# A change to a kernel

A Trainium2 kernel in raw Bass. Each change is traced through the code before it is run; then its result is given, and at the end why.

## The inputs

From the reference program:

~~~python
kernel_name = 'mk_gnn_resnorm_d4_gnn_r32_0ad430'
~~~

The reference program's inputs, by name, type and shape:

~~~text
x: float32 [3125, 128]
src: int32 [53125]
dst: int32 [53125]
edge_attr_20: float32 [53125, 20]
edge_attr_64: float32 [53125, 64]
edge_weight: float32 [53125]
L0_gnn_eps: float32 [4]
L0_gnn_W1: float32 [4, 32, 128]
L0_gnn_b1: float32 [4, 32]
L0_gnn_g1: float32 [4, 32]
L0_gnn_bt1: float32 [4, 32]
L0_gnn_W2: float32 [4, 32, 32]
L0_gnn_b2: float32 [4, 32]
L0_gnn_g2: float32 [4, 32]
L0_gnn_bt2: float32 [4, 32]
L0_gnn_W3: float32 [4, 128, 32]
L0_gnn_b3: float32 [4, 128]
L1_gnn_W1: float32 [128, 320]
L1_gnn_b1: float32 [128]
L1_gnn_W2: float32 [128, 128]
L1_gnn_b2: float32 [128]
L1_gnn_U1: float32 [128, 256]
L1_gnn_c1: float32 [128]
L1_gnn_U2: float32 [128, 128]
L1_gnn_c2: float32 [128]
L2_gnn_W1: float32 [3, 128, 256]
L2_gnn_W2: float32 [3, 256, 128]
L2_gnn_gamma: float32 [3, 256]
L2_gnn_beta: float32 [3, 256]
L2_gnn_t: float32 [3]
L3_gnn_W_in: float32 [128, 128]
L3_gnn_b_in: float32 [128]
L3_gnn_W_f: float32 [128, 20]
L3_gnn_b_f: float32 [128]
L3_gnn_W_out: float32 [128, 128]
L3_gnn_b_out: float32 [128]
~~~

## The kernel

This version passes the check below. Parts that the changes do not touch are left out, as marked.

~~~python
import numpy as np
import concourse.bass as bass
import concourse.mybir as mybir
from contextlib import ExitStack
F32, BF16, F16 = mybir.dt.float32, mybir.dt.bfloat16, mybir.dt.float16
I32, I16 = mybir.dt.int32, mybir.dt.int16
ALU = mybir.AluOpType
ACT = mybir.ActivationFunctionType
AX = mybir.AxisListType
N = 3125
E = 53125
D = 128
P = 125
NT = N // P
NC = E // P
CR = 85
CJ = NC // CR
UH = 3
US = 2 * UH
STEPS = (NC + US - 1) // US
WN = 20
NW = (N + WN - 1) // WN
F = 4
WG = 4
NG = (NW + WG - 1) // WG
WCOLS = NT * WN
WBASE = 512
NKEY = NW + NT
SC = 4
# ... lines 30 to 37 left out
ROW = 24
# ... lines 39 to 44 left out
REACH = 70.0
LOG2 = float(np.log(2.0))
EW, PAIR = 128, 2
PAIRS = -(-E // (PAIR * EW))
TP = PAIRS // 2
# ... lines 50 to 56 stand in the diff
assert STEPS < 256
class Steps:
    def __init__(self, eng, sem, base=0, apart=False):
        self.eng, self.sem, self.base, self.n, self.apart = eng, sem, base, 0, apart
    def __call__(self, ins):
        self.n += 1
        ins.then_inc(self.sem, 1)
        self.eng.wait_ge(self.sem, self.base + self.n)
        if self.apart:
            self.eng.nop(nofuse=True)
class Words:
    def __init__(self, region, at=0, end=None):
        self.region, self.at, self.end = region, at, end or region.shape[1]
    def __call__(self, rows, cols, dt=F32):
        words = cols if dt in (F32, I32) else (cols + 1) // 2
        ap = self.region[:, self.at:self.at + words]
        self.at += words
        assert self.at <= self.end, (self.at, self.end)
        return (ap if dt == F32 else ap.bitcast(dt))[0:rows, 0:cols]
def build(nc, a, out):
    ctx = ExitStack()
    with ctx, nc.allow_non_contiguous_dma(reason="small columns"):
# ... lines 79 to 88 left out
        adj_all = ctx.enter_context(nc.sbuf_tensor("adj", [P, NT * N + WN - 5], F16))
        adj = adj_all[:, 0:NT * N].rearrange("p (s n) -> p s n", n=N)
        work = ctx.enter_context(nc.sbuf_tensor("work", [128, 4 * N], F32))
        small = ctx.enter_context(nc.sbuf_tensor("small", [128, 1256], F32))
        ranges = ctx.enter_context(nc.sbuf_tensor("ranges", [1, RW], I32))
        ident = ctx.enter_context(nc.sbuf_tensor("ident", [128, 128], F32))
        pay = ctx.enter_context(nc.sbuf_tensor("pay", [P, 2 * SC * ROW], F32))
        ps = ctx.enter_context(nc.psum_tensor("ps", [128, 8, 512], F32))
# ... lines 97 to 101 left out
        places = nc.dram_tensor("places", (P, NC), I32, kind="Internal").ap()
        over_d = nc.dram_tensor("over_d", (NC,), I32, kind="Internal").ap()
        x_kept = nc.dram_tensor("x_kept", (D, N), F32, kind="Internal").ap()
        G = dict(nc=nc, a=a, out=out, sem=sem, adj=adj, adj_all=adj_all, over_d=over_d, adj_words=adj_all[:, :].bitcast(F32), work=work, small=small,
# ... lines 106 to 108 left out
        keep = dict(key_v=index(P, F * NW), low_v=index(P, F * NW), key_c=index(P, NC + 1), low_c=index(P, NC + 1),
                    over_n=index(1, 1, I32), over=index(1, NC, I32), place_i=index(P, NC, I32))
# ... lines 111 to 121 left out
def load_range(nc, eng, ranges, row, w, steps, size):
    word = eng.value_load(ranges[0:1, bass.ds(w + NT * row, 1)], min_val=0, max_val=(NC << 8) + steps)
    return nc.s_assert_within(word >> 8, 0, NC), nc.s_assert_within(word & 255, 1, steps)
class Passed:
    def __init__(self, nc, eng, steps):
        self.nc, self.eng, self.top = nc, eng, NT * steps
# ... lines 128 to 130 left out
        return self.nc.s_assert_within(self.eng.snap(self.register, min_val=1, max_val=self.top), 1, self.top)
    def add(self, steps):
        self.eng.reg_add(self.register, self.register, steps)
# ... lines 134 to 136 left out
def prepare(G, keep):
    nc, a, sem, work, ranges, ident, ps = (G[k] for k in ("nc", "a", "sem", "work", "ranges", "ident", "ps"))
# ... lines 139 to 148 left out
    place, earlier, chosen, hot = ([o_(P, n, dt) for _ in range(2)] for n, dt in (
# ... lines 150 to 160 left out
    table, tmp, first, steps_n = w_(1, RW), w_(1, NT), w_(1, NT), w_(1, NT)
    NB = NT + NT % 2
    bin_id, bins = w_(P, NB), w_(1, NB + 1)
    before, rest = w_(P, P, BF16), w_(P, P, BF16)
    ident16 = ident[:, :].bitcast(BF16).rearrange("p (c t) -> p c t", t=2)[0:CR, 0:CR, 1]
    s_rows, s_load, s_const, s_v = sem("rows_loaded"), sem("sources_loaded"), sem("constants_ready"), sem("vector_step")
    s_keys, s_keym, s_hot, s_rank = sem("keys_ready"), sem("keys_reduced"), sem("bin_hot"), sem("bin_ranked")
# ... lines 168 to 172 left out
    HALF = F * NW // 2
    with nc.Block() as block:
# ... lines 175 to 183 left out
        def _(eng):
            imprecise = dict(allow_small_or_imprecise_dtypes=True)
            step = Steps(eng, s_p)
            for out, size in ((lo, 0), (up, 1)):
                eng.iota(out[:, 0:NW], pattern=[[WN, NW]], base=WN * size, channel_multiplier=0,
                         **imprecise).then_inc(s_const, 1)
                eng.iota(out[:, NW:NKEY], pattern=[[P, NT]], base=P * size, channel_multiplier=0,
                         **imprecise).then_inc(s_const, 1)
            eng.iota(chunk_id, pattern=[[1, CJ]], base=1, channel_multiplier=CJ, **imprecise).then_inc(s_const, 1)
            eng.iota(bin_id, pattern=[[1, NB]], base=0, channel_multiplier=0, **imprecise).then_inc(s_const, 1)
            eng.iota(base_w, pattern=[[WBASE, NW]], base=0, channel_multiplier=0, **imprecise).then_inc(s_const, 1)
            eng.iota(win_id, pattern=[[1, NW + 1]], base=0, channel_multiplier=0, **imprecise).then_inc(s_const, 1)
            eng.memset(ident[:, :], 0.0)
            eng.memset(rest, 1.0).then_inc(s_const, 1)
            step(eng.memset(before, 1.0))
            eng.affine_select(out=ident[:, :], in_=ident[:, :], compare_op=ALU.not_equal, fill=1.0, base=0,
                              pattern=[[-1, 128]], channel_multiplier=1).then_inc(s_const, 1)
            eng.affine_select(out=before, in_=before, compare_op=ALU.is_gt, fill=0.0, base=0,
                              pattern=[[1, P]], channel_multiplier=-1)
            eng.affine_select(out=rest, in_=rest, compare_op=ALU.is_ge, fill=0.0, base=0,
                              pattern=[[-1, P]], channel_multiplier=1).then_inc(s_const, 1)
# ... lines 205 to 228 left out
        def _(eng):
            eng.wait_ge(s_const, 11)
# ... lines 231 to 238 left out
            for b, h in MOVES:
                for j in range(CJ):
                    at = (CJ - 1 - j) * NW + h * HALF
# ... lines 242 to 246 left out
            for s in (s_placed, s_bin):
                for _ in range(2):
                    eng.nop(nofuse=True).then_inc(s, 1)
            with eng.Fori(0, NB // 2) as i:
                for k in range(2):
                    eng.wait_ge(s_hot, i * 2 + k + 1)
                    eng.matmul(ps[0:P, 2 * k, 0:NC], before, hot[k], start=True, stop=True)
                    eng.matmul(ps[0:P, 2 * k + 1, 1:NC + 1], rest, hot[k], start=True, stop=True).then_inc(s_rank, 1)
        @block.vector
        def _(eng):
# ... lines 257 to 266 left out
            eng.wait_ge(s_const, 11)
# ... lines 268 to 284 left out
            eng.scalar_tensor_tensor(low16, tile, -float(P), src_r, ALU.mult, ALU.add).then_inc(s_parts, 1)
# ... lines 286 to 310 left out
            eng.scalar_tensor_tensor(over_i, of_win, float(NW - 1), of_chunk, ALU.min, ALU.add).then_inc(s_over, 1)
# ... lines 312 to 343 left out
            def hots(k, h):
                eng.tensor_scalar(hot[k], hi, bin_id[:, bass.ds(h, 1)], None, ALU.is_equal).then_inc(s_hot, 1)
# ... lines 346 to 377 left out
def adjacency(G, keep):
    nc, sem, work, ps, adj_all, adj, places, over_d = (
        G[k] for k in ("nc", "sem", "work", "ps", "adj_all", "adj", "places", "over_d"))
# ... lines 381 to 388 left out
    s_const, s_code, s_used, s_kept = sem("constants_ready"), sem("hots_ready"), sem("hots_used"), sem("window_kept")
    s_over, s_x, s_sum, s_added = sem("list_loaded"), sem("listed_hot"), sem("listed_summed"), sem("listed_added")
    s_place = sem("places_saved")
# ... lines 392 to 400 left out
    with nc.Block() as block:
# ... lines 402 to 407 left out
        def _(eng):
            imprecise = dict(allow_small_or_imprecise_dtypes=True)
# ... lines 410 to 414 left out
        def _(eng):
            eng.wait_ge(s_const, 4)
            def body(g, parity, n):
                for k in range(n):
                    eng.wait_ge(s_used, g * GV + k * F + F)
                    at = low3[:, :, bass.ds(g * WG + k, 1)]
                    eng.tensor_tensor(lows[k].rearrange("p (v c) -> p v c", c=P),
                                      low_iota.unsqueeze(1).to_broadcast([P, F, P]), at.to_broadcast([P, F, P]),
                                      ALU.is_equal)
                    for v in range(F):
                        at = bass.ds(g * WG + (k + v * NW), 1)
                        eng.tensor_scalar(ring[k][v], code, key_v[:, at], None, ALU.is_equal).then_inc(s_code, 1)
# ... lines 427 to 429 left out
            count = listed(eng)
            with eng.Fori(0, count) as i:
                word = eng.value_load(over[0:1, bass.ds(i, 1)], min_val=0, max_val=(NC << 8) + NW - 1)
                c, w = nc.s_assert_within(word >> 8, 0, NC), nc.s_assert_within(word & 255, 0, NW - 1)
                eng.tensor_scalar(low_x, code[:, 0:P], low_c[:, bass.ds(c, 1)], None, ALU.is_equal)
                eng.tensor_scalar(code_x, code, base_w[:, bass.ds(w, 1)], key_c[:, bass.ds(c, 1)],
                                  ALU.add, ALU.is_equal).then_inc(s_x, 1)
                eng.wait_ge(s_sum, i + 1)
                eng.nop(nofuse=True)
                total = ps[0:P, 0, 0:WCOLS].rearrange("p (s c) -> p s c", c=WN)
                at = adj_all[:, bass.ds(w * WN, NT * N - N)].rearrange("p (s n) -> p s n", n=N)[:, :, 0:WN]
                last = adj_all[:, bass.ds(w * WN + (NT * N - N), WN)]
                eng.tensor_tensor(at, at, total[:, 0:NT - 1, :], ALU.add)
                eng.tensor_tensor(last, last, total[:, NT - 1, :], ALU.add).then_inc(s_added, 1)
# ... lines 444 to 446 left out
        def _(eng):
            for _ in range(2 * WG):
                eng.nop(nofuse=True).then_inc(s_kept, 1)
            def body(g, parity, n):
                for k in range(n):
                    eng.wait_ge(s_used, g * GV + k * F + F + GV)
                    w = g * WG + k
                    cols = min(WN, N - w * WN) if isinstance(w, int) else WN
                    out = adj[:, :, w * WN:w * WN + cols] if isinstance(w, int) else adj[:, :, bass.ds(w * WN, cols)]
                    eng.activation(out, ps[0:P, parity * WG + k, 0:WCOLS].rearrange("p (s c) -> p s c", c=WN)[:, :, 0:cols],
                                   ACT.Copy).then_inc(s_kept, 1)
            groups(eng, body)
        @block.tensor
        def _(eng):
            for _ in range(GV):
                eng.nop(nofuse=True).then_inc(s_used, 1)
            def body(g, parity, n):
                for k in range(n):
                    eng.wait_ge(s_kept, g * WG + k + 1)
                    for v in range(F):
                        eng.wait_ge(s_code, g * GV + k * F + v + 1)
                        eng.matmul(ps[0:P, parity * WG + k, 0:WCOLS], lows[k][:, v * P:(v + 1) * P], ring[k][v],
                                   start=v == 0, stop=v == F - 1).then_inc(s_used, 1)
            groups(eng, body)
            eng.wait_ge(s_x, 1)
            count = listed(eng)
# ... lines 473 to 475 left out
def gin(G):
    nc, a, sem, small, ident, ps, adj, T = (G[k] for k in ("nc", "a", "sem", "small", "ident", "ps", "adj", "T"))
    s_ = Words(small)
# ... lines 479 to 486 left out
    YW = 3 * GH + 2
    y_ = Words(T[3])
    parts = y_(P, NT * YW, BF16).rearrange("p (s c) -> p s c", c=YW)
    rest = y_(P, NT * GH).rearrange("p (s c) -> p s c", c=GH)
    X, S, zb, h = T[1], T[2], T[3][0:GH, :], T[2][0:GH, :]
# ... lines 492 to 500 left out
    with nc.Block() as block:
# ... lines 502 to 510 left out
        def _(eng):
# ... lines 512 to 522 left out
            first = once.n
            PER = 12
            with eng.Fori(0, GL) as l:
# ... lines 526 to 534 left out
                eng.memset(parts[:, :, 3 * GH:YW], 1.0).then_inc(s_wl, 1)
                for b, s0, s1 in halves:
# ... lines 537 to 540 left out
                    eng.tensor_tensor(parts[:, s0:s1, 2 * GH:3 * GH], rest[:, s0:s1, :],
                                      parts[:, s0:s1, GH:2 * GH], ALU.subtract).then_inc(s_parts, 1)
# ... lines 543 to 546 left out
                for n in range(2):
# ... lines 548 to 557 left out
                    eng.tensor_tensor(shift, vl[:, 3 * n + 2:3 * n + 3], tmp, ALU.subtract).then_inc(s_aff[n], 1)
# ... lines 559 to 595 left out
        def _(eng):
            eng.wait_ge(s_merge, 1)
            with eng.Fori(0, GL) as l:
# ... lines 599 to 628 left out
                for j, c0, cw in PIECES:
                    eng.wait_ge(s_h[0], l * NP + j + 1)
                    eng.nop(nofuse=True)
# ... lines 632 to 635 left out
def layernorm(G, save_degree=False):
    nc, sem, small, ident, ps, T, deg_row = (G[k] for k in ("nc", "sem", "small", "ident", "ps", "T", "deg_row"))
    s_ = Words(small)
    ones, epsc, inv = s_(D, D), s_(D, 1), s_(P, NT)
    groups = [(g, range(4 * g, min(NT, 4 * g + 4))) for g in range((NT + 3) // 4)]
    z, d, sq = T[1], T[2], T[3]
    s_const, s_z, s_mean, s_d, s_sq = (sem(n) for n in ("constants_ready", "residual_added", "mean_ready",
# ... lines 643 to 645 left out
    with nc.Block() as block:
# ... lines 647 to 652 left out
        def _(eng):
            eng.memset(epsc, EPS_LN)
            eng.memset(ones, 1.0 / D).then_inc(s_const, 1)
# ... lines 656 to 659 left out
            for j, c0, cw in PIECES:
                eng.wait_ge(s_mean, j + 1)
                eng.tensor_tensor(d[:, c0:c0 + cw], z[:, c0:c0 + cw], ps[:, j, 0:cw], ALU.subtract).then_inc(s_d, 1)
            eng.wait_ge(s_sd, 1)
            eng.reciprocal(inv, inv).then_inc(s_inv, 1)
            for g, tiles in groups:
                c0, c1 = tiles[0] * P, (tiles[-1] + 1) * P
                eng.wait_ge(s_spread, g + 1)
                eng.tensor_tensor(T[0][:, c0:c1], d[:, c0:c1], ps[:, g, 0:c1 - c0], ALU.mult)
        @block.tensor
        def _(eng):
            eng.wait_ge(s_const, 1)
# ... lines 672 to 680 left out
            for g, tiles in groups:
                for i, s in enumerate(tiles):
                    ins = eng.matmul(ps[:, g, i * P:(i + 1) * P], inv[:, s:s + 1].to_broadcast([P, D]),
# ... lines 684 to 686 left out
        def _(eng):
# ... lines 688 to 690 left out
            eng.wait_ge(s_const, 1)
            eng.wait_ge(s_var, 1)
            eng.activation(inv, ps[0:P, 7, 0:NT], ACT.Sqrt, bias=epsc[0:P, :]).then_inc(s_sd, 1)
def edge_mlp(G):
    nc, a, sem, work, small, ident, ps, T, p_rows, deg_row, x_kept, pay = (
        G[k] for k in ("nc", "a", "sem", "work", "small", "ident", "ps", "T", "p_rows", "deg_row", "x_kept", "pay"))
    x = T[0]
    groups = [(g, range(4 * g, min(NT, 4 * g + 4))) for g in reversed(range((NT + 3) // 4))]
    quads = [(g, range(4 * g, min(MT, 4 * g + 4))) for g in reversed(range((MT + 3) // 4))]
    NGR, NQ = len(groups), len(quads)
    l_ = Words(work)
# ... lines 702 to 708 stand in the diff
    qw3 = qw.rearrange("p (w c) -> p w c", c=D)
    R = work[:, R_AT:4 * N]
    stage = {g: work[0:P, R_AT + 512 * g:R_AT + 512 * g + len(t) * D] for g, t in groups[1:]}
    stage[NGR - 1] = pay[0:P, 0:D]
    HELD = 8
    h_ = Words(work, QW_AT + 2 * D, QW_AT + HELD * D)
    passed = h_(TP, 2 * VISITS, BF16)
    s_ = Words(small)
    src_i = s_(EW, PAIR * PAIRS, I32)
    hot_all = s_(EW, 2 * PAIR * MW)
    hot = [hot_all[:, b * PAIR * MW:(b + 1) * PAIR * MW] for b in range(2)]
    wa, b1 = hot_all[:, 0:D], hot_all[0:MW, 0:D]
    wb = hot_all[:, D:2 * D]
    iota_v = s_(TP, VISITS)
# ... lines 723 to 735 stand in the diff
        "constants_ready", "places_ready", "tile_cleared", "w1e_loaded", "late_w1e_loaded"))
    s_rows, s_p, s_prow, s_qrow, s_q = (sem(n) for n in (
        "p_product", "p_read_out", "p_rows_written", "q_product", "q_read_out"))
    s_t, s_pass, s_count, s_tab, s_f, s_clear = (sem(n) for n in (
        "table_step", "passed_ready", "passed_counted", "visits_ready", "targets_ready", "sums_cleared"))
    s_km = [sem(f"edges_loaded_{b}") for b in range(KB)]
    s_g = [sem(f"rows_gathered_{b}") for b in range(RING)]
# ... lines 743 to 760 stand in the diff
            e3 = a["dst_all"][0:PAIR * EW * PAIRS].rearrange("(g e) -> g e", e=PAIR * EW)[:, PAIR * EW - 1:PAIR * EW]
            eng.dma_start(last, e3.rearrange("(p j) e -> p (j e)", j=2)).then_inc(s_last, 16)
            eng.dma_start(done, e3.rearrange("g e -> e g")).then_inc(s_last, 16)
            eng.dma_start(wa, a["mlp_w1a"]).then_inc(s_w, 16)
# ... lines 765 to 767 left out
            eng.dma_start(b1, a["mlp_b1"].rearrange("(o c) -> o c", o=1).to_broadcast([MW, D])).then_inc(s_b1, 16)
# ... lines 769 to 773 left out
            eng.wait_ge(s_qrow, NQ)
            eng.wait_ge(s_kept, 16)
            eng.dma_start(dst_f.bitcast(I32), a["dst_cols_all"]).then_inc(s_dst, 16)
            eng.wait_ge(s_count, 1)
# ... lines 778 to 806 stand in the diff
            for g in range(PAIRS + LAG):
# ... lines 808 to 814 stand in the diff
                        c = g * PAIR + k
                        eng.indirect_dma_start(gathered[:, at:at + D], None, p_rows[:, :],
                                               bass.IndirectOffsetOnAxis(ap=src_i[:, c:c + 1], axis=0)
                                               ).then_inc(s_g[g % RING], 16)
                if g >= LAG:
                    eng.wait_ge(s_g[(g - LAG) % RING], 16 * PAIR * ((g - LAG) // RING + 1))
                    eng.nop(nofuse=True).then_inc(s_gd, 1)
        @block.vector
        def _(eng):
            step = Steps(eng, s_t)
            def tiles_of(out):
# ... lines 826 to 832 stand in the diff
            for j in range(2):
                ins = eng.tensor_scalar(passed[:, j * VISITS:(j + 1) * VISITS], iota_v, last_f[:, j:j + 1], None,
                                        ALU.is_gt)
            ins.then_inc(s_pass, 1)
            step(eng.tensor_copy(done_f, done))
            tiles_of(done_f)
# ... lines 839 to 846 stand in the diff
                w0, n_w, tall = tiles[0], len(tiles), min(MW, N - tiles[0] * MW)
                eng.wait_ge(s_qrow, n + 1)
                if w0 == 0:
                    eng.wait_ge(s_kept, 16)
                eng.tensor_tensor(qw3[0:tall, w0:w0 + n_w, :],
                                  ps[0:tall, 4 + g % 4, 0:n_w * D].rearrange("p (s c) -> p s c", c=D),
                                  b1[0:tall, :].unsqueeze(1).to_broadcast([tall, n_w, D]), ALU.add).then_inc(s_q, 1)
            eng.wait_ge(s_dst, 16)
# ... lines 855 to 915 stand in the diff
            eng.dma_start(qw3[FE:128, HELD:MT, :],
                          a["mlp_w1e"].unsqueeze(1).to_broadcast([FE, MT - HELD, D])).then_inc(s_w1e, 16)
# ... lines 918 to 929 stand in the diff
            for n, (g, tiles) in enumerate(groups):
                if n >= 4:
                    eng.wait_ge(s_p, n - 3)
                for i, s in enumerate(tiles):
                    ins = eng.matmul(ps[0:P, g % 4, i * D:(i + 1) * D], x[:, s * P:(s + 1) * P], wa, start=True, stop=True)
                ins.then_inc(s_rows, 1)
            for n, (g, tiles) in enumerate(quads):
                if n >= 4:
                    eng.wait_ge(s_q, n - 3)
                if n == 3:
                    eng.wait_ge(s_p, NGR)
                    eng.wait_ge(s_pass, 1)
                    for j in range(2):
                        tall = TP - j
                        ins = eng.matmul(PASSED, one16[0:tall, :], passed[0:tall, j * VISITS:(j + 1) * VISITS],
                                         start=j == 0, stop=j == 1)
                    ins.then_inc(s_count, 1)
                for i, w in enumerate(tiles):
                    tall = min(MW, N - w * MW)
# ... lines 949 to 988 stand in the diff
    deg, agg, out = T[1][0:1, :], T[1], T[1]
    s_load, s_back, s_m, s_mo = (sem(n) for n in ("weights_loaded", "x_back", "messages_ready", "messages_read_out"))
    s_u, s_uo, s_o = sem("hidden_ready"), sem("hidden_read_out"), sem("update_ready")
    with nc.Block() as block:
# ... lines 993 to 1001 left out
        def _(eng):
            eng.wait_ge(s_load, 128)
            for j, c0, cw in PIECES:
                eng.matmul(ps[:, j, 0:cw], w2, R[:, c0:c0 + cw], start=True, stop=False)
# ... lines 1006 to 1011 left out
            for j, c0, cw in PIECES:
                eng.wait_ge(s_uo, j + 1)
                eng.matmul(ps[:, j, 0:cw], u2, R[:, c0:c0 + cw], start=True, stop=True).then_inc(s_o, 1)
# ... lines 1015 to 1023 left out
        def _(eng):
            for j, c0, cw in PIECES:
                eng.wait_ge(s_u, j + 1)
                eng.activation(R[:, c0:c0 + cw], ps[:, j, 0:cw], ACT.Relu, bias=c1).then_inc(s_uo, 1)
def genconv(G):
    nc, a, sem, small, ranges, ident, ps, adj, T, x_kept = (
        G[k] for k in ("nc", "a", "sem", "small", "ranges", "ident", "ps", "adj", "T", "x_kept"))
# ... lines 1031 to 1034 left out
    s_ = Words(small)
    parts = [s_(P, 3 * D, BF16) for _ in range(2)]
    e = [s_(D, P) for _ in range(2)]
    m, rest = s_(D, P), s_(P, D)
    w1 = s_(D, AH)
    vec = s_(D, 4)
    t_all = s_(D, AL)
    logits, eps_t = s_(D, 2), s_(D, 1)
    ext, lim, spread, top = s_(D, 2), s_(D, 2), s_(D, 1), s_(D, 1)
    shift_s, t_l, before_f, steps_f = s_(D, 1), s_(D, 1), s_(1, 1), s_(1, 1)
    stats, mv, sd, scale, shift, tmp, epsc = (s_(D, n) for n in (6 * NP, 2, 1, 2, 2, 1, 1))
    greatest, shift_z = s_(D, NP), s_(D, 1)
    place = s_(P, 2 * SC, I32)
    pay3 = pay[:, :].rearrange("p (k f) -> p k f", f=ROW)
    SETS = range(2)
    PAIRS = NC // (2 * SC)
    EACH = PAIRS // AL
# ... lines 1052 to 1077 left out
    with nc.Block() as block:
        @block.sync
        def _(eng):
            eng.dma_start(t_all, a["agg_t"].rearrange("(o l) -> o l", o=1).to_broadcast([D, AL])).then_inc(s_t, 16)
# ... lines 1082 to 1096 left out
            eng.wait_ge(s_sc[0], 16 * (PAIRS * SC + NC - PAIRS * 2 * SC))
            eng.wait_ge(s_sc[1], 16 * PAIRS * SC)
# ... lines 1099 to 1124 left out
        def _(eng):
# ... lines 1126 to 1135 left out
            first = once.n
            PER = 20
            with eng.Fori(0, AL) as l:
# ... lines 1139 to 1150 left out
                eng.tensor_scalar(spread, spread, 0.0, float(1 << 19), ALU.max, ALU.min).then_inc(s_spread, 1)
# ... lines 1152 to 1162 left out
                count, before = bands(eng, l)
                with eng.Fori(0, count) as b:
# ... lines 1165 to 1172 left out
                    def message(s, k):
# ... lines 1174 to 1179 left out
                        eng.tensor_tensor(e[k], e[k], m, ALU.mult).then_inc(s_f, 1)
                    def tile(q, s, k, last=False):
# ... lines 1182 to 1185 left out
                        eng.tensor_tensor(rest, MISC, parts[k][:, 0:D], ALU.subtract).then_inc(s_rest, 1)
                        eng.wait_ge(s_rest, n + 1)
                        eng.tensor_copy(parts[k][:, D:2 * D], rest).then_inc(s_mid, 1)
                        eng.wait_ge(s_mid, n + 1)
                        eng.tensor_tensor(parts[k][:, 2 * D:3 * D], rest, parts[k][:, D:2 * D],
                                          ALU.subtract).then_inc(s_parts, 1)
# ... lines 1192 to 1217 left out
                    for j, c0, cw in PIECES:
                        eng.wait_ge(s_sum, r * (2 * NP) + NP + j + 2)
                        d, ac = den[:, c0:c0 + cw], acc[:, c0:c0 + cw]
                        eng.tensor_tensor(d, ps[:, j, 0:cw], d, ALU.mult).then_inc(s_num, 1)
# ... lines 1222 to 1228 left out
                for k in range(2):
# ... lines 1230 to 1240 left out
                    eng.tensor_tensor(sh, vec[:, 2 + k:3 + k], tmp, ALU.subtract).then_inc(s_aff, 1)
# ... lines 1242 to 1252 left out
        def _(eng):
            with eng.Fori(0, AL) as l:
# ... lines 1255 to 1259 left out
                count, before = bands(eng, l)
# ... lines 1261 to 1278 left out
                        def body(s, k, first, last):
                            high(q, s, k, first)
                            if not last and not (isinstance(s, int) and s >= 23):
                                exponential(q, s + 2, k, False)
# ... lines 1283 to 1307 left out
        def _(eng):
# ... lines 1309 to 1311 left out
            with eng.Fori(0, AL) as l:
                eng.wait_ge(s_band, l + 1)
                eng.nop(nofuse=True)
                count, before = bands(eng, l)
# ... lines 1316 to 1318 left out
                with eng.Fori(0, count) as b:
                    r = before + b
                    for q in range(2):
# ... lines 1322 to 1326 left out
                        def products(s, k, first, last):
                            n = r * (2 * NT) + q * NT + s
                            eng.wait_ge(s_parts, n + 2)
                            for i in range(3):
                                for j, c0, cw in PIECES:
                                    if first and i == 0:
                                        if q == 0 and j == 0:
                                            eng.wait_ge(s_num, r * NP + 1)
                                        if q == 1 and j in ACT_P:
                                            eng.wait_ge(s_dena, r * len(ACT_P) + ACT_P.index(j) + 1)
                                        if q == 1 and j in DVE_P:
                                            eng.wait_ge(s_denv, r * len(DVE_P) + DVE_P.index(j) + 1)
                                    if isinstance(s, int):
                                        cols = adj[:, s, c0:c0 + cw]
                                    else:
                                        cols = adj[:, bass.ds(s, 1), c0:c0 + cw].rearrange("p o c -> p (o c)")
                                    ins = eng.matmul(ps[:, j, 0:cw], parts[k][:, i * D:(i + 1) * D], cols,
                                                     start=first and i == 0, stop=last and i == 2,
                                                     skip_group_check=True)
                                    if last and i == 2:
                                        ins.then_inc(s_sum, 1)
                            if not last:
                                ins.then_inc(s_used, 1)
                        transpose(0, 0)
                        def both(s, k, first, last):
# ... lines 1352 to 1374 left out
def interaction(G):
    nc, a, sem, work, small, ranges, ident, ps, T = (
        G[k] for k in ("nc", "a", "sem", "work", "small", "ranges", "ident", "ps", "T"))
    h_rows, edge_rows = G["h_rows"], G["edge_rows"]
    x, S = T[0], T[2]
    S_late = work[:, 2 * N - P:3 * N]
    HALVES = range(2)
# ... lines 1382 to 1387 left out
    gathered, pre, soft, msg, hot = ([free(P, UH * n) for _ in HALVES] for n in (D, D, D, D, P))
    attr_t = [free(UH * ROW, P) for _ in HALVES]
    attr, rel, rcut = free(P, US * ROW), free(P, US), free(P, US)
    iota, tile_lo, idx = free(P, P), free(P, NT), [free(P, UH, I32) for _ in HALVES]
    b_in, zero, w_f = free(P, D), free(1, D, BF16), free(UH * ROW, UH * D)
    s_ = Words(small)
# ... lines 1394 to 1396 left out
    s_load, s_const, s_er, s_dst = sem("weights_loaded"), sem("constants_ready"), sem("edge_rows_loaded"), sem("dst_ready")
    s_rows, s_h, s_hrow, s_wz = sem("rows_ready"), sem("h_read_out"), sem("h_rows_written"), sem("weights_zeroed")
    s_st, s_rel, s_hot, s_agg = sem("attributes_staged"), sem("places_ready"), sem("hots_ready"), sem("edges_summed")
    s_idx, s_g, s_tr, s_at, s_prod, s_pre, s_min, s_exp, s_ln, s_soft, s_msg = (
# ... lines 1401 to 1406 left out
    SUM, PROD, TRANS = ps[:, 7, 0:P], [ps[0:P, h, 0:UH * D] for h in HALVES], [ps[0:UH * ROW, 2 + h, 0:P] for h in HALVES]
    WEIGHTS = 16 * (2 + 2 * UH)
    s_in, s_one = sem("input_weights_loaded"), sem("rows_completed")
    def units(eng, body, first=None, second=None):
        def at(start, u):
# ... lines 1412 to 1415 left out
        with eng.Fori(0, NT) as w:
            start, count = load_range(nc, eng, ranges, R_SRC, w, STEPS, US)
# ... lines 1418 to 1423 left out
        return eng.snap(register, min_val=1, max_val=NT * STEPS)
    with nc.Block() as block:
# ... lines 1426 to 1448 left out
        def _(eng):
            imprecise = dict(allow_small_or_imprecise_dtypes=True)
# ... lines 1451 to 1470 left out
            def body(w, c, q):
                for h in HALVES:
                    eng.wait_ge(s_msg[h], q + 1)
                    eng.nop(nofuse=True)
                    eng.tensor_copy(idx[h], dst_i[:, bass.ds(c + h * UH, UH)]).then_inc(s_idx[h], 1)
                    eng.wait_ge(s_idx[h], q + 1)
                    eng.nop(nofuse=True)
                    for k in range(UH):
                        eng.indirect_dma_start(gathered[h][:, k * D:(k + 1) * D], None, h_rows[:, :],
                                               bass.IndirectOffsetOnAxis(ap=idx[h][:, k:k + 1], axis=0)
                                               ).then_inc(s_g[h], 16)
            units(eng, body)
        @block.vector
        def _(eng):
# ... lines 1485 to 1502 left out
            def hots(q):
                eng.wait_ge(s_agg, q + 1)
                for k in range(US):
                    ins = eng.tensor_scalar(hot[k // UH][:, k % UH * P:(k % UH + 1) * P], iota, rel[:, k:k + 1],
                                            rcut[:, k:k + 1], ALU.is_equal, ALU.mult)
                ins.then_inc(s_hot, 1)
# ... lines 1509 to 1514 left out
            def body(w, c, q):
                for h in HALVES:
                    eng.wait_ge(s_tr[h], q + 1)
                eng.nop(nofuse=True)
                eng.tensor_copy(attr, row3[:, bass.ds(c, US), :].rearrange("p c f -> p (c f)")).then_inc(s_st, 1)
                for h in HALVES:
                    eng.wait_ge(s_tr[h], q + 2)
                    eng.tensor_copy(attr_t[h], TRANS[h]).then_inc(s_at[h], 1)
                hots(q)
                eng.wait_ge(s_hot, q + 1)
                eng.wait_ge(s_st, q + 1)
                eng.tensor_scalar(rel, at3[:, :, SRC_C], tile_lo[:, bass.ds(w, 1)], None, ALU.subtract)
                eng.tensor_copy(rcut, at3[:, :, RCUT_C]).then_inc(s_rel, 1)
                for h in HALVES:
                    message(q, h)
                for h in HALVES:
                    eng.wait_ge(s_pre[h], q + 2)
                    eng.wait_ge(s_msg[h], q + 1)
                    eng.tensor_scalar(soft[h], pre[h], A_MAX, None, ALU.min).then_inc(s_min[h], 1)
                eng.wait_ge(s_rel, q + 1)
# ... lines 1535 to 1544 left out
            def body(w, c, q, first=False):
                for h in HALVES:
                    eng.wait_ge(s_prod[h], q + 1)
                    eng.wait_ge(s_soft[h], q + 1)
                    eng.activation(pre[h], PROD[h], ACT.Copy).then_inc(s_pre[h], 1)
                for h in HALVES:
                    eng.wait_ge(s_min[h], q + 1)
                    eng.activation(soft[h], soft[h], ACT.Exp).then_inc(s_exp[h], 1)
                for h in HALVES:
                    eng.wait_ge(s_exp[h], q + 1)
                    eng.activation(soft[h], soft[h], ACT.Ln, bias=half[0:P, :], scale=0.5).then_inc(s_ln[h], 1)
                if first:
                    evacuate(w)
# ... lines 1558 to 1560 left out
        def _(eng):
# ... lines 1562 to 1595 left out
            def first(w, c, q):
# ... lines 1597 to 1605 left out
            def body(w, c, q):
                front(q)
                totals(q)
# ... lines 1609 to 1647 left out
def layout(inputs):
# ... lines 1649 to 1653 left out
    dst_all = np.concatenate([i["dst"], np.full(over, N, np.int32)]).astype(np.int32)
# ... lines 1655 to 1667 left out
    r.update(mlp_w1a=w1[:D], mlp_w1b=w1[D:2 * D], mlp_w1e=w1[2 * D:], mlp_b1=i["L1_gnn_b1"],
             mlp_w2=i["L1_gnn_W2"].T, mlp_b2=i["L1_gnn_b2"], mlp_u1a=u1[:D], mlp_u1b=u1[D:],
             mlp_c1=i["L1_gnn_c1"], mlp_u2=i["L1_gnn_U2"].T, mlp_c2=i["L1_gnn_c2"])
    gb = np.stack([i["L2_gnn_gamma"].reshape(AL, 2, D), i["L2_gnn_beta"].reshape(AL, 2, D)], axis=1)
    r.update(agg_w1=i["L2_gnn_W1"].transpose(1, 0, 2).reshape(D, AL * AH),
             agg_w2=i["L2_gnn_W2"].reshape(AL * 2, D, D).transpose(1, 0, 2),
             agg_vec=gb.transpose(3, 0, 1, 2).reshape(D, AL * 4), agg_t=i["L2_gnn_t"])
    r.update(int_w_in=i["L3_gnn_W_in"].T, int_b_in=i["L3_gnn_b_in"], int_w_f=i["L3_gnn_W_f"].T,
             int_b_f=i["L3_gnn_b_f"], int_w_out=i["L3_gnn_W_out"].T, int_b_out=i["L3_gnn_b_out"])
# ... lines 1677 to 1688 left out
~~~

## The check

Each version is built for the chip and then run in the instruction-level simulator with its race detector on. The run must end, and the outputs must be finite and agree with the reference within bounds. A version can fail by a data race, a semaphore race, a deadlock, NaN or inf, wrong values, a read of memory that it has not written, or a refusal by the build. The simulator fills memory that was never written with NaN and refuses most reads of bytes that still belong to an earlier tile. The race detector takes semaphore waits and drains, with what follows from them, as order. Queue order serves between TensorE's matmuls and transposes, except in the row-tile case below; on another engine it does not order a compute instruction's write after an earlier compute instruction's read, whatever the distance. It also counts as data races, when nothing orders them, two engines on one PSUM bank and 32-partition quadrant, reads included; two matmuls from different row tiles of one tiling mode into one bank and quadrant; and two Pool instructions in which different Q7 cores both read or both write the same 16 partitions, the cores being counted from each operand's start partition. A wait on an engine's compute instruction covers its earlier compute instructions. Most reads of SBUF or PSUM bytes last written under another tensor's name are refused, padding included.

## Change 1, to the kernel above

~~~diff
--- before.py
+++ after.py
@@ -50,7 +50,7 @@
 MW = 64
 MT = -(-N // MW)
 VISITS = PAIRS + MT - 1
-KB, RING, LAG = 4, 4, 2
+KB, RING, LAG = 3, 4, 2
 assert PAIRS == 2 * TP and VISITS == 256 and N - (MT - 1) * MW < MW
 R_DST, R_SRC, R_BAND = range(3)
 RW = 2 * NT + 6
@@ -702,7 +702,8 @@
     gathered, dst_f = l_(EW, RING * PAIR * D), l_(EW, PAIR * PAIRS)
     rows = [l_(EW, PAIR * D) for _ in range(2)]
     kmat = [l_(128, PAIR * EW) for _ in range(KB)]
-    node_id, iota = l_(MW, MT), l_(EW, MW)
+    tile_v = l_(EW, VISITS)
+    node, iota = l_(MW, 1), l_(EW, MW)
     QW_AT, R_AT = 4 * N - MT * MW - MT * D, 4 * N - MT * MW
     assert l_.at <= QW_AT
     qw = work[:, QW_AT:R_AT]
@@ -723,13 +724,12 @@
     visit = iota_v[0:1, :].bitcast(I32)
     done = s_(1, PAIRS, I32)
     done_f = done.bitcast(F32)
-    tile_lo = s_(EW, MT)
     last, group_id = s_(TP, 2, I32), s_(TP, 2)
     last_f = last.bitcast(F32)
-    one16 = s_(TP, 1, BF16)
+    one16 = s_(TP, EW, BF16)
     PROD = [ps[0:EW, b, 0:PAIR * D] for b in range(2)]
     SUM = [ps[:, 4 + b, 0:MW] for b in range(2)]
-    PASSED = ps[0:1, 3, 0:VISITS]
+    PASSED = ps[0:EW, 3, 0:VISITS]
     s_last, s_w, s_b1, s_kept, s_src, s_dst = (sem(n) for n in (
         "last_edges_loaded", "weights_loaded", "bias_loaded", "x_kept", "sources_loaded", "targets_loaded"))
     s_const, s_place, s_qw, s_w1e, s_late = (sem(n) for n in (
@@ -743,18 +743,20 @@
     s_ht, s_prod, s_gd, s_add, s_relu, s_hot, s_tot, s_r = (sem(n) for n in (
         "hots_by_node", "preactivation", "groups_gathered", "rows_added", "relu_ready", "hots_by_edge", "pair_summed",
         "tile_added"))
-    def pair_of(v):
-        return nc.s_assert_within(v & 255, 0, PAIRS - 1)
-    def tile_of(v):
-        return nc.s_assert_within(v >> 8, 0, MT - 1)
-    def load_visit(eng, v):
-        at = v if isinstance(v, int) else nc.s_assert_within(v, 0, VISITS - 1)
-        return eng.value_load(visit[0:1, bass.ds(at, 1)], min_val=0, max_val=((MT - 1) << 8) + PAIRS - 1)
-    def quads_of(eng, body):
-        body(0, True, False)
-        with eng.Fori(1, VISITS // KB - 1) as i:
-            body(i * KB, False, False)
-        body(VISITS - KB, False, True)
+    def visits_of(eng, v, n):
+        at = visit[0:1, max(v, 0):min(v + n, VISITS)]
+        _, words = nc.values_load_multi_w_load_instructions(
+            at, engines=[eng.engine], min_val=0, max_val=(MT - 1) * MW * 65536 + PAIR * (PAIRS - 1),
+            skip_runtime_bounds_check_because="each word is made of a pair below PAIRS and a tile below the tile count")
+        return dict(zip(range(max(v, 0), min(v + n, VISITS)), words))
+    WITHIN = "both parts of a visit's word are bounded by the way the table is made"
+    def column_of(word):
+        return nc.s_assert_within(word & 511, 0, PAIR * (PAIRS - 1), skip_runtime_bounds_check_because=WITHIN)
+    def slot_of(word, slots):
+        return nc.s_assert_within(word & (PAIR * (slots - 1)), 0, PAIR * (slots - 1),
+                                  skip_runtime_bounds_check_because=WITHIN)
+    def node_of(word):
+        return nc.s_assert_within(word >> 16, 0, (MT - 1) * MW, skip_runtime_bounds_check_because=WITHIN)
     with nc.Block() as block:
         @block.sync
         def _(eng):
@@ -778,29 +780,29 @@
             eng.dma_start(qw3[FE:128, 0:HELD, :],
                           a["mlp_w1e"].unsqueeze(1).to_broadcast([FE, HELD, D])).then_inc(s_late, 16)
             eng.wait_ge(s_tab, 1)
-            def body(v0, first, end):
-                for b in range(KB):
-                    v = v0 + b
-                    g = pair_of(load_visit(eng, v))
-                    eng.wait_ge(s_prod, v + 1)
-                    eng.dma_start(kmat[b][0:MW, :].bitcast(I32),
-                                  a["dst_all"].rearrange("(o e) -> o e", o=1)[:, bass.ds(g * (PAIR * EW), PAIR * EW)]
-                                  .to_broadcast([MW, PAIR * EW])).then_inc(s_km[b], 16)
-                    eng.dma_start(kmat[b][MW:128, :],
-                                  a["edge_attr_64"][:, bass.ds(g * (PAIR * EW), PAIR * EW)]).then_inc(s_km[b], 16)
-            quads_of(eng, body)
+            for v in range(VISITS):
+                if v % 8 == 0:
+                    words = visits_of(eng, v, 8)
+                c, b = column_of(words[v]), v % KB
+                if v >= KB:
+                    eng.wait_ge(s_prod, v - KB + 1)
+                eng.dma_start(kmat[b][0:MW, :].bitcast(I32),
+                              a["dst_all"].rearrange("(o e) -> o e", o=1)[:, bass.ds(c * EW, PAIR * EW)]
+                              .to_broadcast([MW, PAIR * EW])).then_inc(s_km[b], 16)
+                eng.dma_start(kmat[b][MW:128, :],
+                              a["edge_attr_64"][:, bass.ds(c * EW, PAIR * EW)]).then_inc(s_km[b], 16)
         @block.gpsimd
         def _(eng):
             imprecise = dict(allow_small_or_imprecise_dtypes=True)
             eng.iota(group_id, pattern=[[1, 2]], base=0, channel_multiplier=2, **imprecise).then_inc(s_const, 1)
             eng.iota(iota_v, pattern=[[1, VISITS]], base=0, channel_multiplier=0, **imprecise).then_inc(s_const, 1)
             eng.memset(one16, 1.0).then_inc(s_const, 1)
-            eng.iota(tile_lo, pattern=[[MW, MT]], base=0, channel_multiplier=0, **imprecise).then_inc(s_const, 1)
             eng.memset(qw3[0:MW, MT - 1, :], 0.0).then_inc(s_qw, 1)
             eng.wait_ge(s_qrow, NQ)
             eng.wait_ge(s_kept, 16)
-            eng.iota(node_id, pattern=[[MW, MT]], base=0, channel_multiplier=1, **imprecise).then_inc(s_place, 1)
+            eng.iota(node, pattern=[[0, 1]], base=0, channel_multiplier=1, **imprecise).then_inc(s_place, 1)
             eng.iota(iota, pattern=[[1, MW]], base=0, channel_multiplier=0, **imprecise).then_inc(s_place, 1)
+            eng.iota(tile_v, pattern=[[1, VISITS]], base=0, channel_multiplier=0, **imprecise).then_inc(s_place, 1)
             eng.wait_ge(s_src, 16)
             eng.wait_ge(s_tab, 1)
             eng.wait_ge(s_prow, 16 * NGR)
@@ -808,7 +810,7 @@
                 if g < PAIRS:
                     if g >= RING:
                         n = eng.value_load(done[0:1, g - RING:g - RING + 1], min_val=1, max_val=VISITS)
-                        eng.wait_ge(s_add, nc.s_assert_within(n, 1, VISITS) + 2)
+                        eng.wait_ge(s_add, nc.s_assert_within(n, 1, VISITS))
                         eng.nop(nofuse=True)
                     for k in range(PAIR):
                         at = (g % RING * PAIR + k) * D
@@ -826,7 +828,7 @@
                 step(eng.tensor_scalar(out, out, 1.0 / MW, 0.5 / MW - 0.5, ALU.mult, ALU.add))
                 step(eng.tensor_scalar(out, out, MAGIC, -MAGIC, ALU.add, ALU.add))
             eng.wait_ge(s_last, 32)
-            eng.wait_ge(s_const, 4)
+            eng.wait_ge(s_const, 3)
             step(eng.tensor_copy(last_f, last))
             tiles_of(last_f)
             step(eng.tensor_tensor(last_f, last_f, group_id, ALU.add))
@@ -839,8 +841,9 @@
             step(eng.scalar_tensor_tensor(done_f, iota_v[0:1, 0:PAIRS], 1.0, done_f, ALU.add, ALU.add))
             step(eng.tensor_copy(done, done_f))
             eng.wait_ge(s_count, 1)
-            step(eng.tensor_scalar(iota_v[0:1, :], iota_v[0:1, :], 256.0, None, ALU.mult))
-            eng.scalar_tensor_tensor(visit, PASSED, -255.0, iota_v[0:1, :], ALU.mult, ALU.add).then_inc(s_tab, 1)
+            step(eng.tensor_scalar(iota_v[0:1, :], iota_v[0:1, :], float(MW * 65536), None, ALU.mult))
+            eng.scalar_tensor_tensor(visit, PASSED[0:1, :], float(PAIR - MW * 65536), iota_v[0:1, :],
+                                     ALU.mult, ALU.add).then_inc(s_tab, 1)
             eng.wait_ge(s_b1, 16)
             eng.wait_ge(s_qw, 1)
             for n, (g, tiles) in enumerate(quads):
@@ -855,61 +858,51 @@
             eng.tensor_copy(dst_f, dst_f.bitcast(I32)).then_inc(s_f, 1)
             eng.wait_ge(s_prow, 16 * NGR)
             eng.memset(R, 0.0).then_inc(s_clear, 1)
-            for s in (s_add, s_r):
-                for _ in range(2):
-                    eng.nop(nofuse=True).then_inc(s, 1)
-            eng.wait_ge(s_place, 2)
+            eng.wait_ge(s_place, 3)
             eng.wait_ge(s_tab, 1)
             eng.wait_ge(s_f, 1)
-            eng.wait_ge(s_q, NQ)
+            step(eng.tensor_tensor(tile_v, tile_v, PASSED, ALU.subtract))
+            step(eng.tensor_scalar(tile_v, tile_v, float(MW), None, ALU.mult))
+            eng.nop(nofuse=True).then_inc(s_tab, 1)
             eng.wait_ge(s_clear, 1)
-            eng.nop(nofuse=True)
-            def hots(v, b, word, i):
-                g, w = pair_of(word), tile_of(word)
-                eng.wait_ge(s_km[b], i)
+            def hots(v, word):
+                b, c = v % KB, column_of(word)
+                eng.wait_ge(s_km[b], 32 * (v // KB + 1))
+                eng.tensor_scalar(kmat[b][0:MW, :], kmat[b][0:MW, :].bitcast(I32), node[:, 0:1], tile_v[0:MW, v:v + 1],
+                                  ALU.subtract, ALU.is_equal).then_inc(s_ht, 1)
+                if v >= 2:
+                    eng.wait_ge(s_tot, v - 1)
+                for k in range(PAIR):
+                    ins = eng.tensor_scalar(hot[v % 2][:, k * MW:(k + 1) * MW], iota, tile_v[:, v:v + 1],
+                                            dst_f[:, bass.ds(c + k, 1)], ALU.add, ALU.is_equal)
+                ins.then_inc(s_hot, 1)
+            def add(v, word):
+                eng.wait_ge(s_gd, nc.s_assert_within((word & 511) >> 1, 0, PAIRS - 1,
+                                                     skip_runtime_bounds_check_because=WITHIN) + 1)
+                eng.wait_ge(s_prod, v + 1)
+                if v >= 2:
+                    eng.wait_ge(s_tot, v - 1)
                 eng.nop(nofuse=True)
-                eng.tensor_scalar(kmat[b][0:MW, :], kmat[b][0:MW, :].bitcast(I32), node_id[:, bass.ds(w, 1)], None,
-                                  ALU.is_equal).then_inc(s_ht, 1)
+                eng.tensor_tensor(rows[v % 2], PROD[v % 2], gathered[:, bass.ds(slot_of(word, RING) * D, PAIR * D)],
+                                  ALU.add).then_inc(s_add, 1)
+            def collect(v, word):
                 eng.wait_ge(s_tot, v + 1)
-                eng.nop(nofuse=True)
-                for k in range(PAIR):
-                    ins = eng.tensor_scalar(hot[b % 2][:, k * MW:(k + 1) * MW], iota, tile_lo[:, bass.ds(w, 1)],
-                                            dst_f[:, bass.ds(g * PAIR + k, 1)], ALU.add, ALU.is_equal)
-                ins.then_inc(s_hot, 1)
-            def add(v, b, word):
-                g = pair_of(word)
-                eng.wait_ge(s_gd, g + 1)
-                eng.wait_ge(s_prod, v + KB + 1)
-                eng.wait_ge(s_tot, v + 1)
-                eng.nop(nofuse=True)
-                eng.tensor_tensor(rows[b % 2], PROD[b % 2],
-                                  gathered[:, bass.ds((g & (RING - 1)) * (PAIR * D), PAIR * D)],
-                                  ALU.add).then_inc(s_add, 1)
-            def collect(v, b, word):
-                w = tile_of(word)
-                eng.wait_ge(s_tot, v + 3)
-                eng.wait_ge(s_r, v + 2)
-                eng.nop(nofuse=True)
-                r = R[:, bass.ds(w * MW, MW)]
-                eng.tensor_tensor(r, r, SUM[b % 2], ALU.add).then_inc(s_r, 1)
-            def body(v0, first, end):
-                words = {0: load_visit(eng, v0)}
-                if first:
-                    hots(0, 0, words[0], 32)
-                else:
-                    words[-1] = load_visit(eng, v0 - 1)
-                for b in range(KB):
-                    v = v0 + b
-                    if b < KB - 1 or not end:
-                        words[b + 1] = load_visit(eng, v + 1)
-                        n = (v0 // KB if isinstance(v0, int) else v0 >> 2) + (b + 1) // KB
-                        hots(v + 1, (b + 1) % KB, words[b + 1], n * 32 + 32)
-                    add(v, b, words[b])
-                    if b or not first:
-                        collect(v - 1, (b - 1) % KB, words[b - 1])
-                if end:
-                    collect(VISITS - 1, KB - 1, words[KB - 1])
-            quads_of(eng, body)
+                if v:
+                    eng.wait_ge(s_r, v)
+                r = R[:, bass.ds(node_of(word), MW)]
+                eng.tensor_tensor(r, r, SUM[v % 2], ALU.add).then_inc(s_r, 1)
+            words = visits_of(eng, 0, 8)
+            hots(0, words[0])
+            for v in range(VISITS):
+                if v % 8 == 6 and v + 2 < VISITS:
+                    words = {k: words[k] for k in words if k >= v - 1}
+                    words.update(visits_of(eng, v + 2, 8))
+                if v + 1 < VISITS:
+                    hots(v + 1, words[v + 1])
+                add(v, words[v])
+                if v:
+                    collect(v - 1, words[v - 1])
+            collect(VISITS - 1, words[VISITS - 1])
         @block.scalar
         def _(eng):
             eng.dma_start(x_kept[:, :], x).then_inc(s_kept, 16)
@@ -918,12 +911,9 @@
             for n, (g, tiles) in enumerate(groups):
                 eng.wait_ge(s_rows, n + 1)
                 eng.activation(stage[g], ps[0:P, g % 4, 0:len(tiles) * D], ACT.Copy).then_inc(s_p, 1)
-            def body(v0, first, end):
-                for b in range(KB):
-                    eng.wait_ge(s_add, v0 + (b + 3))
-                    eng.nop(nofuse=True)
-                    eng.activation(rows[b % 2], rows[b % 2], ACT.Relu).then_inc(s_relu, 1)
-            quads_of(eng, body)
+            for v in range(VISITS):
+                eng.wait_ge(s_add, v + 1)
+                eng.activation(rows[v % 2], rows[v % 2], ACT.Relu).then_inc(s_relu, 1)
         @block.tensor
         def _(eng):
             eng.wait_ge(s_w, 32)
@@ -949,40 +939,37 @@
                     ins = eng.matmul(ps[0:tall, 4 + g % 4, i * D:(i + 1) * D], x[:, w * MW:w * MW + tall], wb,
                                      start=True, stop=True)
                 ins.then_inc(s_qrow, 1)
-            for s, n in ((s_prod, KB), (s_tot, 2)):
-                for _ in range(n):
-                    eng.nop(nofuse=True).then_inc(s, 1)
             eng.wait_ge(s_q, NQ)
             eng.wait_ge(s_w1e, 16)
             eng.wait_ge(s_late, 16)
             eng.wait_ge(s_tab, 1)
             eng.nop(nofuse=True)
-            def products(v, b):
-                w = tile_of(load_visit(eng, v))
+            def products(v, word):
+                b, w = v % KB, node_of(word)
                 eng.wait_ge(s_ht, v + 1)
-                eng.wait_ge(s_add, v + 1)
-                eng.nop(nofuse=True)
+                if v >= 2:
+                    eng.wait_ge(s_add, v - 1)
                 for k in range(PAIR):
-                    ins = eng.matmul(PROD[b % 2][:, k * D:(k + 1) * D], kmat[b][:, k * EW:(k + 1) * EW],
-                                     qw[:, bass.ds(w * D, D)], start=True, stop=True)
+                    ins = eng.matmul(PROD[v % 2][:, k * D:(k + 1) * D], kmat[b][:, k * EW:(k + 1) * EW],
+                                     qw[:, bass.ds(w * (D // MW), D)], start=True, stop=True)
                 ins.then_inc(s_prod, 1)
-            def total(v, b):
+            def total(v):
                 eng.wait_ge(s_hot, v + 1)
                 eng.wait_ge(s_relu, v + 1)
-                eng.wait_ge(s_r, v + 1)
-                eng.nop(nofuse=True)
+                if v >= 2:
+                    eng.wait_ge(s_r, v - 1)
                 for k in range(PAIR):
-                    ins = eng.matmul(SUM[b % 2], rows[b % 2][:, k * D:(k + 1) * D], hot[b % 2][:, k * MW:(k + 1) * MW],
+                    ins = eng.matmul(SUM[v % 2], rows[v % 2][:, k * D:(k + 1) * D], hot[v % 2][:, k * MW:(k + 1) * MW],
                                      start=k == 0, stop=k == PAIR - 1)
                 ins.then_inc(s_tot, 1)
-            def body(v0, first, end):
-                if first:
-                    products(0, 0)
-                for b in range(KB):
-                    if b < KB - 1 or not end:
-                        products(v0 + b + 1, (b + 1) % KB)
-                    total(v0 + b, b)
-            quads_of(eng, body)
+            words = visits_of(eng, 0, 8)
+            products(0, words[0])
+            for v in range(VISITS):
+                if v % 8 == 7 and v + 1 < VISITS:
+                    words = visits_of(eng, v + 1, 8)
+                if v + 1 < VISITS:
+                    products(v + 1, words[v + 1])
+                total(v)
     n_ = Words(small)
     w2, u1a, u1b, u2 = (n_(D, D) for _ in range(4))
     b2, c1, c2 = n_(1, D), n_(D, 1), n_(D, 1)
~~~

### Trace

1. The hunks, in order.
   - KB goes from 4 to 3.
   - `node_id` becomes `node` [64,1] plus `tile_v` [128,256] in `work`.
   - `tile_lo` goes from `small`, `one16` widens to 128 columns, and PASSED covers 128 partitions of bank 3.
   - The loader becomes `visits_of`, with `column_of`, `slot_of` and `node_of` as decoders.
   - The sync loop is unrolled over 256 visits with `s_prod` waits from v = 3.
   - Pool loses one iota, gains `tile_v`, and drops `+ 2` on `s_add`.
   - Vector packs `visit` with a factor of MW*65536, makes `tile_v`, and runs unrolled `hots`, `add` and `collect`.
   - Scalar and tensor loops are unrolled, and the initial nop increments go.

2. Constants: PAIRS = ceil(53125/256) = 208, TP = 104, MT = 49, VISITS = 208 + 48 = 256. `work` words: gathered 1024, dst_f 416, rows 512, kmat 768, tile_v 256, node 1, iota 64, in all 3041; QW_AT = 12500 - 3136 - 6272 = 3092, so the assertion holds. `small`: 416 + 256 + 256 + 208 + 2 + 2 + 64 = 1204 of 1256. Space closes.

3. Does the wider PASSED meet other users of bank 3? The x products use banks 0 to 3 and are evacuated by scalar; the PASSED matmul follows `eng.wait_ge(s_p, NGR)`. Later PROD holds banks 0 and 1 and SUM banks 4 and 5, so bank 3 stays intact for `tile_v - PASSED`. The operands are `one16[0:tall, :]` and `passed[0:tall, ...]`, with `tall` 104 and then 103: an output of 128 partitions by 256 columns, 1 KiB, inside one bank. `one16` is written on Pool under `s_const`, now 3 increments (group_id, iota_v, one16), matching `wait_ge(s_const, 3)`. Closed.

4. Are the new names written before use? `node`, `iota` and `tile_v` each increment `s_place`; vector waits 3. They follow `s_qrow` NQ and `s_kept` 16. The two `step` calls on `tile_v` wait on their own completions, so the later scalar reads are ordered. Closed.

5. Vector dropped `wait_ge(s_q, NQ)`, which ordered its read of `b1` before writes to `hot[0]` over the same words. The `step` calls on `tile_v` wait on later vector instructions, and such a wait covers earlier ones. wa and wb are read by tensor matmuls that the `s_qrow` waits cover. Closed.

6. Buffer reuse with counts starting at zero. `kmat`: visit 3 reuses buffer 0 after `s_prod >= 1`; vector waits 32*(3//3+1) = 64. PROD: products(2) waits `s_add >= 1`. Rows: add(2) waits `s_tot >= 1`. SUM: total(2) waits `s_r >= 1`, from collect(0). Hots(2) waits `s_tot >= 1`. At v = 255, products and total wait 256 on `s_ht` and `s_relu`, and 254 on `s_add` and `s_r`, all reachable. The R update in collect(v) waits `s_r >= v`. These close if the decoded words are right.

7. Decoding. The table is `PASSED * (2 - 4194304) + 4194304 * v`, meant to be 2^22*(v-p) + 2p, with p the pair and w = v - p the tile. The old table used 256*w + p, under 2^14. Is the new one exact? The Trainium skill's VectorE page says the compute is FP32 internally and integers are exact only below 2^24. Here w reaches 48, so the word reaches about 2^27.6, where the fp32 spacing is 16, while 2p needs multiples of 2. It is not representable.

8. The product rounds sooner still. For p = 9 it is -(9*2^22 - 18), magnitude near 37.7 million, between 2^25 and 2^26, spacing 4. In units of 4 that is 9*2^20 - 4.5; the tie goes to the even 9*2^20 - 4. The sum then gives low part 16: pair 8 in place of 9. For p up to 8 the spacing is at most 2 and the words are exact. If only the sum were rounded, the same loss would begin at w = 8 (2^25, spacing 4, odd p).

9. What does pair 8 do in the visits of pair 9? `column_of` gives 16, so sync loads pair 8's edges. Vector's `add` waits `s_gd >= 9` and reads `gathered` at slot 16 & 6 = 0, `slot_of * D` = columns 0 to 255.

10. Who writes slot 0 then? Pool at g = 12: it waits `s_add >= done[8]`, where `done` comes from a separate exact calculation, then issues `indirect_dma_start` into (12 % 4 * 2 + k) * 128, columns 0 to 255. `done[8]` counts adds through pair 8 only. The adds of pair 9 come after it, and nothing they wait for covers group 12, nor does group 12's issue wait for them. Is there an ordering line through another engine? `s_prod` and `s_tot` lead to tensor, scalar and sync, none of which waits for Pool's gather 12. So the gather's write and vector's read of the same SBUF bytes are unordered: a data race, on every schedule.

11. A later consequence. At p = 22 the product is in units of 8: 22*2^19 - 5.5, tie to -6, low part 48, pair 24. The add waits `s_gd >= 25`. Pool's iteration 25 leaves `s_gd` at 24 (LAG 2), and iteration 26 waits `s_add >= done[22]`, which needs this add. That is a hang, should the run get so far. At p = 45 the low part becomes 96 instead of 90, the same kind of fault.

12. Weighing. The outputs would also be wrong in value, since `tile_v` stays right while edges and gathered rows come from another pair. In order of execution the race on `gathered` slot 0 at pair 9 comes first, then the hang near pair 22, then wrong outputs. The forecast is a data race reported first, with the hang as the nearest alternative.

Verdict before the run: it fails with a data race (chance of passing: 7 in 100).

### Result

The version failed with a data race.

~~~text
RaceCondition: Single-core race (core 0)
READ(work) without proper synchronization with prior op WRITE(work) that updates rows_gathered_0_1 to 112, but this READ only waited on rows_gathered_0_1 >= 96. The prior op is SDMA packets on SWDGE queue 0 (qPoolDynamic) engines 0,1,2,3,4,5,6,7,8,9,10,11,12,13,14,15 (#24 on engine 0).
Prior Instruction I-5144 :  PL DMACopy out=[dt.float32@work_set:[[12500, 128], [1, 128]]] in=[dt.float32@p_rows_set:[[128, 3125], [1, 128]], dt.int32@small_set+24:[[1256, 128], [1, 1]], R[Pool_last_index_5142]] queue=qPoolDynamic mode=Copy oob_is_err=True cce_op=AluOpType.bypass single_packet=False ant_dge_precooked=False  update:S[rows_gathered_0_1]+=16
Current Instruction I-9510 : DVE TensorTensor out=[dt.float32@work_set+1696:[[12500, 128], [1, 256]]] in=[dt.float32@ps_set+512:[[4096, 128], [1, 256]], dt.float32@work_set:R[DVE_tmp_9517][[12500, 128], [1, 256]]] op=AluOpType.add  update:S[rows_added_1]++1
~~~

## Trying a fix

Steps 7 to 10 found this fault: packing with `MW * 65536` exceeds exact fp32, so pair 9 decodes as 8. The DVE read, writing `rows[1]` at `work_set+1696`, waited on `rows_gathered_0_1 >= 96`, group 8's count; the Pool DMA reaching 112 is group 12's first gather into slot 0.

~~~diff
--- before.py
+++ after.py
@@ -747,5 +747,5 @@
         at = visit[0:1, max(v, 0):min(v + n, VISITS)]
         _, words = nc.values_load_multi_w_load_instructions(
-            at, engines=[eng.engine], min_val=0, max_val=(MT - 1) * MW * 65536 + PAIR * (PAIRS - 1),
+            at, engines=[eng.engine], min_val=0, max_val=(MT - 1) * MW * 512 + PAIR * (PAIRS - 1),
             skip_runtime_bounds_check_because="each word is made of a pair below PAIRS and a tile below the tile count")
         return dict(zip(range(max(v, 0), min(v + n, VISITS)), words))
@@ -757,5 +757,5 @@
                                   skip_runtime_bounds_check_because=WITHIN)
     def node_of(word):
-        return nc.s_assert_within(word >> 16, 0, (MT - 1) * MW, skip_runtime_bounds_check_because=WITHIN)
+        return nc.s_assert_within(word >> 9, 0, (MT - 1) * MW, skip_runtime_bounds_check_because=WITHIN)
     with nc.Block() as block:
         @block.sync
@@ -842,6 +842,6 @@
             step(eng.tensor_copy(done, done_f))
             eng.wait_ge(s_count, 1)
-            step(eng.tensor_scalar(iota_v[0:1, :], iota_v[0:1, :], float(MW * 65536), None, ALU.mult))
-            eng.scalar_tensor_tensor(visit, PASSED[0:1, :], float(PAIR - MW * 65536), iota_v[0:1, :],
+            step(eng.tensor_scalar(iota_v[0:1, :], iota_v[0:1, :], float(MW * 512), None, ALU.mult))
+            eng.scalar_tensor_tensor(visit, PASSED[0:1, :], float(PAIR - MW * 512), iota_v[0:1, :],
                                      ALU.mult, ALU.add).then_inc(s_tab, 1)
             eng.wait_ge(s_b1, 16)
~~~

The factor becomes 32768. The largest intermediates are 255 * 32768 = 8355840 and 207 * 32766 = 6782562, both below 2^24, so every word is exact. The low nine bits hold 2p up to 414, and the shift by 9 returns 64w up to 3072. No semaphore count or space total changes. The remaining risk is a fault in visits past pair 9 that the early race hid; the recounted waits show none, so a pass is likely. Chance of passing: 90 in 100.

The patched version passed the check.

The run confirms that words packed with a factor of 32768 decode rightly through all 256 visits, with no second fault behind the race; the patched version was not run on a chip. The patch cures the fault by exact arithmetic. It adds no wait and gives up neither the unrolled loops nor the three `kmat` buffers. Its four lines are one packing scheme, not tested one by one.

## Why change 1 failed

The rule that decides: VectorE computes in FP32, exact for integers only below 2^24 (the Trainium skill, VectorE page). It binds the two terms of `scalar_tensor_tensor(visit, ...)` as well as their sum.

The old table was protected by its size: 256·255 = 65280 and 255·207 = 52785 are far below the limit.

A chip would be harmed too: the same FP32 rounding picks the wrong edges and rows.

The trace in hindsight. Steps 7 to 10 decided it and hold: the rounding of pair 9 to pair 8, then the unordered refill of slot 0 by group 12.

The hang of step 11 was not run in the failing version, and the patched version lacks it because its words are exact. The space, `b1` and reuse counts of steps 2, 5 and 6 gain support from the patched version, which keeps those lines and passed. The rounding arithmetic of step 8 rested on no left-out line.

To carry over. When a change packs two indices into one word by VectorE arithmetic, bound every intermediate product, not only the final word, against 2^24, or show that a larger value is a multiple of the fp32 spacing at its size, as `4194304 * v` is here. Then trace which semaphore and buffer a misread index would select.
